# A change to a kernel

A Trainium2 kernel in Tile. Each change is traced through the code before it is run; then its result is given, and at the end why.

## The inputs

From the reference program:

~~~python
kernel_name = 'mk_seq_preln_d1_jaxref_r4_ae8c2d'
_drawn_inputs = setup_inputs
def setup_inputs(seed: int=0):
    np.random.seed(seed)
    _w = jnp.asarray
    def _L0_attn_setup():
        import jax, jax.numpy as jnp
        import numpy as np
        B, N, DIM, H = (2, 512, 256, 16)
        DH = DIM // H
        SCALE = DH ** (-0.5)
        def _rotary_emb(n, d, dtype):
            inv_freq = 1.0 / 10000.0 ** (jnp.arange(0, d, 2, dtype=jnp.float32) / d)
            freqs = jnp.outer(jnp.arange(n, dtype=jnp.float32), inv_freq)
            return jnp.concatenate([freqs, freqs], axis=-1).astype(dtype)
        def _rotate_half(x):
            x1, x2 = jnp.split(x, 2, axis=-1)
            return jnp.concatenate([-x2, x1], axis=-1)
        def _apply_rotary(freqs, t):
            return t * jnp.cos(freqs) + _rotate_half(t) * jnp.sin(freqs)
        key = jax.random.key(seed)
        ks = jax.random.split(key, 4)
        x = jax.random.normal(ks[0], (B, N, DIM), dtype=jnp.float32)
        Wq = jax.random.normal(ks[1], (DIM, DIM), dtype=jnp.float32) * DIM ** (-0.5)
        Wkv = jax.random.normal(ks[2], (DIM, DIM), dtype=jnp.float32) * DIM ** (-0.5)
        Wout = jax.random.normal(ks[3], (DIM, DIM), dtype=jnp.float32) * DIM ** (-0.5)
        bout = jnp.zeros((DIM,), dtype=jnp.float32)
        return {'x': x, 'Wq': Wq, 'Wkv': Wkv, 'Wout': Wout, 'bout': bout}
    _L0_attn_in = _L0_attn_setup()
    def _L0_ffn_setup():
        import jax, jax.numpy as jnp
        import numpy as np
        B, S, D = (4, 1024, 256)
        DD = 4 * D
        N_EXPERTS = 8
        CAPACITY = 1.0
        LN_EPS = 1e-05
        key = jax.random.key(seed)
        ks = jax.random.split(key, 8)
        s1 = 1.0 / np.sqrt(D)
        s2 = 1.0 / np.sqrt(DD)
        return {'x': jax.random.normal(ks[0], (B, S, D), jnp.float32), 'gate_w': jax.random.normal(ks[1], (N_EXPERTS, D), jnp.float32) * 0.02, 'ln_w': jnp.ones((D,), jnp.float32), 'ln_b': jnp.zeros((D,), jnp.float32), 'fc1s': jax.random.normal(ks[2], (N_EXPERTS, DD, D), jnp.float32) * s1, 'b1s': jax.random.normal(ks[3], (N_EXPERTS, DD), jnp.float32) * s1, 'fc2s': jax.random.normal(ks[4], (N_EXPERTS, D, DD), jnp.float32) * s2, 'b2s': jax.random.normal(ks[5], (N_EXPERTS, D), jnp.float32) * s2}
    _L0_ffn_in = _L0_ffn_setup()
    _d = {'L0_attn_x': _L0_attn_in['x'], 'L0_attn_Wq': _L0_attn_in['Wq'], 'L0_attn_Wkv': _L0_attn_in['Wkv'], 'L0_attn_Wout': _L0_attn_in['Wout'], 'L0_attn_bout': _L0_attn_in['bout'], 'L0_ffn_gate_w': _L0_ffn_in['gate_w'], 'L0_ffn_ln_w': _L0_ffn_in['ln_w'], 'L0_ffn_ln_b': _L0_ffn_in['ln_b'], 'L0_ffn_fc1s': _L0_ffn_in['fc1s'], 'L0_ffn_b1s': _L0_ffn_in['b1s'], 'L0_ffn_fc2s': _L0_ffn_in['fc2s'], 'L0_ffn_b2s': _L0_ffn_in['b2s']}
    _x0 = _d['L0_attn_x']
    _d['L0_attn_x'] = jax.random.normal(jax.random.fold_in(jax.random.key(seed), 1), (8, 1024, 256), dtype=_x0.dtype)
    del _x0
    return _d
def setup_inputs(seed=0):
    import zlib
    import numpy as np
    out = dict(_drawn_inputs(seed))
    spreads = {'L0_attn_bout': (0.0, 0.1), 'L0_ffn_ln_w': (1.0, 0.6), 'L0_ffn_ln_b': (0.0, 0.8)}
    factors = {'L0_ffn_b1s': 8.0, 'L0_ffn_b2s': 8.0}
    for name, (base, spread) in spreads.items():
        noise = np.random.default_rng([zlib.crc32(name.encode()), seed]).standard_normal(out[name].shape)
        drawn = base * np.exp(spread * noise) if base else spread * noise
        out[name] = jnp.asarray(drawn.astype(out[name].dtype))
    for name, factor in factors.items():
        out[name] = (out[name] * factor).astype(out[name].dtype)
    return out
~~~

## The kernel

This version passes the check below. Parts that the changes do not touch are left out, as marked.

~~~python
from contextlib import ExitStack
import concourse.bass as bass
import concourse.tile as tile
from concourse import mybir
# ... lines 5 to 10 stand in the diff
ALU = mybir.AluOpType
AX = mybir.AxisListType
PSUM = bass.MemoryType.PSUM
DRAM = bass.MemoryType.DRAM
P = 128
H = 16
DH = 16
HS = 32
EPS = 1e-5
@with_exitstack
def preln_attention_moe_kernel(
    ctx: ExitStack,
    tc: tile.TileContext,
    x: bass.AP,
    wq: bass.AP,
    wkv: bass.AP,
    wout: bass.AP,
    bout: bass.AP,
    gate_t: bass.AP,
    ln_w: bass.AP,
    ln_b: bass.AP,
    fc1_t: bass.AP,
    b1_t: bass.AP,
    fc2_t: bass.AP,
    b2: bass.AP,
    cos_t: bass.AP,
    sin_t: bass.AP,
    out: bass.AP,
):
    nc = tc.nc
    B, N, D = x.shape
    E = gate_t.shape[1]
    FF = fc1_t.shape[2]
    T = N // P
    DC = D // P
    FC = FF // P
    NT = B * T
    K = B * N // E
    KT = K // P
    ROW = D + E
    NG = H // 4
    QW = 512
    assert DC == 2 and T == 8 and N == 2 * QW and K % (4 * P) == 0 and KT <= 8
    const = ctx.enter_context(tc.tile_pool(name="const", bufs=1))
    dram = ctx.enter_context(tc.tile_pool(name="scratch", bufs=1, space=DRAM))
    rows_d = dram.tile([B * N, ROW], F32, name="rows_d")
    out_rows = out.rearrange("b n d -> (b n) d")
    ident = const.tile([P, P], F32, name="ident")
    make_identity(nc, ident)
# ... lines 60 to 96 stand in the diff
        cos = wts.tile([P, T, DH // 2], F32, name="cos")
        nc.scalar.dma_start(cos, cos_t.rearrange("(t p) d -> p t d", p=P))
        sin = wts.tile([P, T, 2, DH // 2], F32, name="sin")
        nc.scalar.dma_start(
            sin.rearrange("p t a d -> p t (a d)"), sin_t.rearrange("(t p) d -> p t d", p=P)
        )
        wo = wts.tile([P, DC, D], F32, name="wo")
        nc.scalar.dma_start(wo, wout.rearrange("(c p) d -> p c d", p=P))
        gate = wts.tile([P, DC, E], F32, name="gate")
# ... lines 106 to 259 stand in the diff
                            lhsT=aoT[:, c, t * P : (t + 1) * P],
                            rhs=wo[:, c, :],
# ... lines 262 to 280 stand in the diff
                        lhsT=xfT[:, c, t * P : (t + 1) * P],
                        rhs=gate[:, c, :],
# ... lines 283 to 340 stand in the diff
    act = ctx.enter_context(tc.tile_pool(name="act", bufs=2))
    hot = ctx.enter_context(tc.tile_pool(name="hot", bufs=2))
    weights = {}
    def load_weights(e):
        w1 = wpool.tile([P, DC, FF], F32, tag="w1", name=f"w1_{e}")
        nc.sync.dma_start(w1, fc1_t[e].rearrange("(c p) f -> p c f", p=P))
        w2 = wpool.tile([P, FC, D], F32, tag="w2", name=f"w2_{e}")
        nc.sync.dma_start(w2, fc2_t[e].rearrange("(c p) d -> p c d", p=P))
        weights[e] = (w1, w2)
    load_weights(0)
    lnw = sel.tile([P, DC], F32, name="lnw")
    nc.scalar.dma_start(lnw, ln_w)
    lnb = sel.tile([P, DC], F32, name="lnb")
    nc.scalar.dma_start(lnb, ln_b)
    b1 = sel.tile([P, E * FC], F32, name="b1")
    nc.scalar.dma_start(b1, b1_t)
    b2b = sel.tile([P, E, D], F32, name="b2b")
    nc.scalar.dma_start(
        b2b.rearrange("p e d -> p (e d)"),
        b2.rearrange("e d -> (e d)").unsqueeze(0).to_broadcast([P, E * D]),
    )
    ones = sel.tile([P, P], F32, name="ones")
    nc.gpsimd.memset(ones, 1.0)
    earlier = sel.tile([P, P], F32, name="earlier")
    nc.gpsimd.affine_select(
        out=earlier, in_=ones, compare_op=ALU.is_gt, fill=0.0, base=0,
        pattern=[[1, P]], channel_multiplier=-1,
    )
    carry = sel.tile([P, 2 * E, NT], F32, name="carry")
    nc.gpsimd.memset(carry, 1.0)
    nc.gpsimd.memset(carry[:, :, 0:1], 0.0)
    lane_i = sel.tile([P, P], I32, name="lane_i")
    nc.gpsimd.iota(lane_i, pattern=[[1, P]], base=0, channel_multiplier=0)
    lane = sel.tile([P, P], BF16, name="lane")
    nc.vector.tensor_copy(lane, lane_i)
    part_i = sel.tile([P, 1], I32, name="part_i")
    nc.gpsimd.iota(part_i, pattern=[[0, 1]], base=0, channel_multiplier=1)
    part = sel.tile([P, 1], F32, name="part")
    nc.vector.tensor_copy(part, part_i)
    with tc.tile_pool(name="ps_sel", bufs=2, space=PSUM) as ps_sel:
        thr = sel.tile([P, E], I32, name="thr")
        nc.vector.memset(thr, 0)
        for bit in range(29, -1, -1):
            cand = it.tile([P, E], I32, tag="cand", name="cand")
            nc.vector.tensor_scalar(cand, thr, 1 << bit, None, ALU.bitwise_or)
            ge = it.tile([P, E, NT], F32, tag="ge", name="ge")
            nc.vector.tensor_tensor(
                ge, scores, cand.bitcast(F32).unsqueeze(2).to_broadcast([P, E, NT]), ALU.is_ge
            )
            cnt = it.tile([P, E], F32, tag="cnt", name="cnt")
            nc.vector.tensor_reduce(cnt, ge, AX.X, ALU.add)
            tot = ps_sel.tile([P, E], F32, tag="tot", name="tot")
            nc.tensor.matmul(tot, lhsT=ones, rhs=cnt, start=True, stop=True)
            keep = it.tile([P, E], I32, tag="keep", name="keep")
            nc.vector.tensor_scalar(
                keep, tot, float(K) - 0.5, float(1 << bit), ALU.is_ge, ALU.mult
            )
            nc.vector.tensor_tensor(thr, thr, keep, ALU.bitwise_or)
        above = sel.tile([P, 2, E, NT], F32, name="above")
        thr_b = thr.bitcast(F32).unsqueeze(2).to_broadcast([P, E, NT])
        nc.vector.tensor_tensor(above[:, 0], scores, thr_b, ALU.is_gt)
        nc.vector.tensor_tensor(above[:, 1], scores, thr_b, ALU.is_equal)
        per_tile = ps_sel.tile([P, 2, E * NT], F32, tag="cum", name="per_tile")
        in_tile = ps_sel.tile([P, 2, E * NT], F32, tag="cum", name="in_tile")
        for s in range(2):
            src = above[:, s].rearrange("p e t -> p (e t)")
            nc.tensor.matmul(per_tile[:, s, :], lhsT=ones, rhs=src, start=True, stop=True)
            nc.tensor.matmul(in_tile[:, s, :], lhsT=earlier, rhs=src, start=True, stop=True)
        pertile = sel.tile([P, 2 * E, NT], F32, name="pertile")
        nc.scalar.copy(
            pertile.rearrange("p r t -> p (r t)"), per_tile.rearrange("p s c -> p (s c)")
        )
        upto = sel.tile([P, 2 * E, NT], F32, name="upto")
        nc.vector.tensor_tensor_scan(
            upto.rearrange("p r t -> p (r t)"),
            carry.rearrange("p r t -> p (r t)"),
            pertile.rearrange("p r t -> p (r t)"),
            0.0,
            ALU.mult,
            ALU.add,
        )
        rank = sel.tile([P, 2 * E, NT], F32, name="rank")
        nc.vector.tensor_tensor(rank, upto, pertile, ALU.subtract)
        rank_f = rank.rearrange("p r t -> p (r t)")
        nc.vector.tensor_tensor(
            rank_f, in_tile.rearrange("p s c -> p (s c)"), rank_f, ALU.add
        )
    n_above = upto[:, 0:E, NT - 1 : NT].to_broadcast([P, E, NT])
    tie_rank = sel.tile([P, E, NT], F32, name="tie_rank")
    nc.vector.tensor_tensor(tie_rank, rank[:, E : 2 * E, :], n_above, ALU.add)
    in_k = sel.tile([P, E, NT], F32, name="in_k")
    nc.vector.tensor_scalar(in_k, tie_rank, float(K) - 0.5, None, ALU.is_lt)
    nc.vector.tensor_tensor(above[:, 1], above[:, 1], in_k, ALU.mult)
    FAR = 64.0 * P
    place = sel.tile([P, E, NT], F32, name="place")
    nc.vector.tensor_scalar(place, rank[:, 0:E, :], FAR, None, ALU.subtract)
    nc.vector.tensor_tensor(place, place, above[:, 0], ALU.mult)
    nc.vector.tensor_scalar(tie_rank, tie_rank, FAR, None, ALU.subtract)
    nc.vector.tensor_tensor(tie_rank, tie_rank, above[:, 1], ALU.mult)
    nc.vector.tensor_tensor(place, place, tie_rank, ALU.add)
    place_i = sel.tile([P, E, NT], I32, name="place_i")
    nc.vector.tensor_scalar(place_i, place, FAR, None, ALU.add)
    part_of = sel.tile([P, 2, E, NT], I32, name="part_of")
    nc.vector.tensor_scalar(part_of[:, 0], place_i, 127, None, ALU.bitwise_and)
    nc.vector.tensor_scalar(part_of[:, 1], place_i, 7, None, ALU.logical_shift_right)
    split = sel.tile([P, 2, E, NT], BF16, name="split")
    nc.vector.tensor_copy(split, part_of)
    ps_t = ctx.enter_context(tc.tile_pool(name="ps_t", bufs=1, space=PSUM))
    ps_h = ctx.enter_context(tc.tile_pool(name="ps_h", bufs=3, space=PSUM))
    ps_o = ctx.enter_context(tc.tile_pool(name="ps_o", bufs=2, space=PSUM))
    ps_i = ctx.enter_context(tc.tile_pool(name="ps_i", bufs=1, space=PSUM))
    def token_list(e):
        low = hot.tile([P, NT, P], BF16, tag="low", name=f"low_{e}")
        nc.vector.tensor_tensor(
            low,
            split[:, 0, e, :].unsqueeze(2).to_broadcast([P, NT, P]),
            lane.unsqueeze(1).to_broadcast([P, NT, P]),
# ... lines 458 to 460 left out
        nc.vector.tensor_tensor(
            high,
            split[:, 1, e, :].unsqueeze(2).to_broadcast([P, NT, KT]),
            lane[:, 0:KT].unsqueeze(1).to_broadcast([P, NT, KT]),
# ... lines 465 to 467 left out
        nc.vector.tensor_scalar(ids[:, :, 0, :], high, part, None, ALU.mult)
        nc.vector.tensor_tensor(
            ids[:, :, 1, :],
            high,
            lane[:, 0:NT].unsqueeze(2).to_broadcast([P, NT, KT]),
            ALU.mult,
# ... lines 474 to 484 left out
        nc.vector.tensor_scalar(base, pi[:, 1, :], float(P), None, ALU.mult)
        idx = it.tile([P, KT], I32, tag="idx", name=f"idx_{e}", bufs=3)
        nc.vector.tensor_tensor(idx, pi[:, 0, :], base, ALU.add)
        return idx
    def gather(e, idx, half):
        g = act.tile([P, 4, ROW], F32, tag="g", name=f"g_{e}_{half}")
        for j in range(4):
            t = 4 * half + j
            nc.gpsimd.indirect_dma_start(
                out=g[:, j, :],
                out_offset=None,
                in_=rows_d[:, :],
# ... lines 497 to 499 left out
    def expert(e, idx, half, g):
        w1, w2 = weights[e]
        pt = ps_t.tile([P, DC, 4, P], F32, tag="pt", name="ps_y")
        for c in range(DC):
            for j in range(4):
                nc.tensor.transpose(pt[:, c, j, :], g[:, j, c * P : (c + 1) * P], ident)
        yT = act.tile([P, DC, 512], F32, tag="yT", name=f"yT_{e}_{half}")
        for c in range(DC):
            nc.vector.tensor_scalar(
                yT[:, c, :],
                pt[:, c].rearrange("p j q -> p (j q)"),
                lnw[:, c : c + 1],
                lnb[:, c : c + 1],
                ALU.mult,
                ALU.add,
            )
        hT = act.tile([P, FC, 512], F32, tag="hT", name=f"hT_{e}_{half}")
        for f in range(FC):
            ph = ps_h.tile([P, 512], F32, tag="ph", name="ps_h")
            for c in range(DC):
                nc.tensor.matmul(
# ... lines 521 to 524 left out
                    stop=(c == DC - 1),
# ... lines 526 to 529 left out
        for j in range(4):
            t = 4 * half + j
            po = ps_o.tile([P, D], F32, tag="po", name="ps_o")
            for f in range(FC):
                nc.tensor.matmul(
                    po,
# ... lines 536 to 540 left out
            o = act.tile([P, D], F32, tag="o", name="o", bufs=4)
            nc.vector.tensor_tensor(o, po, b2b[:, e, :], ALU.add)
            nc.vector.tensor_scalar(o, o, g[:, j, D + e : D + e + 1], None, ALU.mult)
            nc.gpsimd.indirect_dma_start(
# ... lines 545 to 548 left out
                compute_op=ALU.add,
            )
    n_half = KT // 4
    jobs = [(e, half) for e in range(E) for half in range(n_half)]
    lists = {0: token_list(0)}
    gathered = gather(0, lists[0], 0)
    for n, (e, half) in enumerate(jobs):
        if half == 0 and e + 1 < E:
# ... lines 557 to 562 left out
        expert(e, lists[e], half, now)
def _rotary_tables(n, d):
# ... lines 565 to 568 left out
    cos, sin = np.cos(freq).astype(np.float32), np.sin(freq).astype(np.float32)
    return cos, np.concatenate([-sin, sin], axis=1)
def kernel(**inputs):
    import numpy as np
    import concourse.bacc as bacc
    from concourse.bass_utils import run_bass_kernel_spmd
# ... lines 575 to 578 left out
    cos, sin = _rotary_tables(x.shape[1], DH)
    arrays = {
# ... lines 581 to 592 left out
        "cos_t": cos,
# ... lines 594 to 597 left out
    args = [
        nc.dram_tensor(k, v.shape, mybir.dt.from_np(v.dtype), kind="ExternalInput").ap()
        for k, v in arrays.items()
    ]
    args.append(nc.dram_tensor("out_0", x.shape, F32, kind="ExternalOutput").ap())
# ... lines 603 to 606 left out
~~~

## The check

Each version is built for the chip and then run in the instruction-level simulator with its race detector on. The run must end, and the outputs must be finite and agree with the reference within bounds. A version can fail by a data race, a semaphore race, a deadlock, NaN or inf, wrong values, a read of memory that it has not written, or a refusal by the build. The simulator fills memory that was never written with NaN and refuses most reads of bytes that still belong to an earlier tile. Tile gives a tile its slot at its first write; tiles of one tag take their slots in the order in which the code first writes them, while other ready work may be reordered; a deadlock over slots is found when the kernel is built.

## Change 1, to the kernel above

~~~diff
--- before.py
+++ after.py
@@ -5,6 +5,7 @@
 from concourse.masks import make_identity
 from concourse._compat import with_exitstack
 F32 = mybir.dt.float32
+F32R = mybir.dt.float32r
 BF16 = mybir.dt.bfloat16
 I32 = mybir.dt.int32
 AF = mybir.ActivationFunctionType
@@ -60,37 +61,18 @@
     mhalf = const.tile([P, T], F32, name="mhalf")
     nc.gpsimd.memset(mhalf, -0.5)
     scores = const.tile([P, E, NT], F32, name="scores")
-    def layer_stats(pool, src, tag):
-        mv = pool.tile([P, T, 2], F32, tag=f"mv_{tag}", name=f"mv_{tag}")
-        for t in range(T):
-            st = pool.tile([P, nc.vector.BN_STATS_DIM], F32, tag="bnst", name="bnst", bufs=4)
-            nc.vector.bn_stats(st, src[:, t, :])
-            nc.vector.bn_aggr(mv[:, t, :], st)
-        ve = pool.tile([P, T], F32, tag=f"ve_{tag}", name=f"ve_{tag}")
-        nc.vector.tensor_scalar(ve, mv[:, :, 1], EPS, None, ALU.add)
-        rstd = pool.tile([P, T], F32, tag=f"rs_{tag}", name=f"rs_{tag}")
-        nc.gpsimd.tensor_tensor(rstd, ve, mhalf, ALU.pow)
-        return mv, rstd
-    def normalise(dst, src, stats):
-        mv, rstd = stats
-        for t in range(T):
-            nc.vector.tensor_scalar(
-                dst[:, t, :], src[:, t, :], mv[:, t, 0:1], rstd[:, t : t + 1],
-                ALU.subtract, ALU.mult,
-            )
     with ExitStack() as actx:
         wts = actx.enter_context(tc.tile_pool(name="wts", bufs=1))
-        sb = actx.enter_context(tc.tile_pool(name="sb", bufs=2))
+        side = actx.enter_context(tc.tile_pool(name="side", bufs=2))
         one = actx.enter_context(tc.tile_pool(name="one", bufs=1))
+        kq = actx.enter_context(tc.tile_pool(name="kq", bufs=3))
         prob = actx.enter_context(tc.tile_pool(name="prob", bufs=6))
         small = actx.enter_context(tc.tile_pool(name="small", bufs=2))
-        ps = actx.enter_context(tc.tile_pool(name="ps", bufs=3, space=PSUM))
-        ps_av = actx.enter_context(tc.tile_pool(name="ps_av", bufs=2, space=PSUM))
-        xs, qks, outs, grp = {}, {}, {}, {}
-        def load_x(b):
-            xs[b] = sb.tile([P, T, D], F32, tag="x", name=f"x_{b}")
-            nc.sync.dma_start(xs[b], x[b].rearrange("(t p) d -> p t d", p=P))
-        load_x(0)
+        ps_e = actx.enter_context(tc.tile_pool(name="ps_e", bufs=2, space=PSUM))
+        ps_m = actx.enter_context(tc.tile_pool(name="ps_m", bufs=3, space=PSUM))
+        ps_av = actx.enter_context(tc.tile_pool(name="ps_av", bufs=1, space=PSUM))
+        actx.enter_context(tc.manual_schedule())
+        T2 = T // 2
         wqkv = wts.tile([P, DC, 2, D], F32, name="wqkv")
         nc.sync.dma_start(wqkv[:, :, 0, :], wq.rearrange("(c p) d -> p c d", p=P))
         nc.sync.dma_start(wqkv[:, :, 1, :], wkv.rearrange("(c p) d -> p c d", p=P))
@@ -106,154 +88,270 @@
         nc.scalar.dma_start(gate, gate_t.rearrange("(c p) e -> p c e", p=P))
         bo = wts.tile([P, D], F32, name="bo")
         nc.scalar.dma_start(bo, bout.to_broadcast([P, D]))
-        qk_bufs = []
+        VS = DH + 1
+        v_bufs = []
         for i in range(2):
-            t_ = wts.tile([P, T, 2, H, HS], F32, name=f"qk{i}")
-            nc.gpsimd.memset(t_[:, :, :, :, DH:HS], 0.0)
-            nc.gpsimd.memset(t_[:, :, 1, :, DH : DH + 1], 1.0)
-            qk_bufs.append(t_)
-        def transposed(dst, src, c):
-            pt = ps.tile([P, 2, 512], F32, tag="ps", name="ps_t")
-            flat = pt.rearrange("p a b -> p (a b)")
-            for t in range(T):
-                nc.tensor.transpose(flat[:, t * P : (t + 1) * P], src(t, c), ident)
-            nc.scalar.copy(dst, flat)
+            t_ = wts.tile([P, T, H * VS + HS - VS], F32, name=f"v{i}")
+            nc.gpsimd.memset(t_, 1.0)
+            v_bufs.append(t_)
+        blank = wts.tile([P, 2, QW], F32, name="blank")
+        nc.gpsimd.memset(blank, 0.0)
+        top_bufs = []
+        for i in range(2):
+            t_ = wts.tile([P, 2, QW], F32R, name=f"top{i}")
+            nc.gpsimd.tensor_copy(t_, blank)
+            top_bufs.append(t_)
+        ones_f = wts.tile([P, P], F32, name="ones_f")
+        nc.gpsimd.memset(ones_f, 1.0)
+        ones_r = wts.tile([P, P], F32R, name="ones_r")
+        nc.gpsimd.tensor_copy(ones_r, ones_f)
+        halves, outs, grp = {}, {}, {}
+        def row_stats(src, tag):
+            mv = small.tile([P, T2, 2], F32, tag=f"mv_{tag}", name=f"mv_{tag}")
+            for t in range(T2):
+                st = small.tile([P, nc.vector.BN_STATS_DIM], F32, tag="bnst", name="bnst", bufs=4)
+                nc.vector.bn_stats(st, src[:, t, :])
+                nc.vector.bn_aggr(mv[:, t, :], st)
+                if t % 2 == 1:
+                    yield
+            ve = small.tile([P, T2], F32, tag=f"ve_{tag}", name=f"ve_{tag}")
+            nc.gpsimd.tensor_scalar(ve, mv[:, :, 1], EPS, None, ALU.add)
+            rstd = small.tile([P, T2], F32, tag=f"rs_{tag}", name=f"rs_{tag}")
+            nc.gpsimd.tensor_tensor(rstd, ve, mhalf[:, 0:T2], ALU.pow)
+            return mv, rstd
+        def scaled(dst, src, stats):
+            mv, rstd = stats
+            for t in range(T2):
+                nc.gpsimd.tensor_scalar(
+                    dst[:, t, :], src[:, t, :], mv[:, t, 0:1], rstd[:, t : t + 1],
+                    ALU.subtract, ALU.mult,
+                )
+        def transposed(dst, src):
+            pt = ps_m.tile([P, QW], F32, tag="m", name="ps_t")
+            for t in range(T2):
+                nc.tensor.transpose(pt[:, t * P : (t + 1) * P], src(t), ident)
+            nc.scalar.copy(dst, pt)
         def prologue(b):
-            xt = xs[b]
-            xn = sb.tile([P, T, D], F32, tag="n", name=f"xn_{b}")
-            normalise(xn, xt, layer_stats(small, xt, "a"))
-            for t in range(T):
-                nc.gpsimd.tensor_tensor(xt[:, t, :], xt[:, t, :], bo, ALU.add)
-            xnT = one.tile([P, DC, N], F32, tag="T", name=f"xnT_{b}")
-            for c in range(DC):
-                transposed(xnT[:, c, :], lambda t, c: xn[:, t, c * P : (c + 1) * P], c)
-            qk = qks[b] = qk_bufs[b % 2]
-            for t2 in range(T // 2):
-                pp = ps.tile([P, 2, 512], F32, tag="ps", name="ps_p")
-                for i in range(2):
-                    t = 2 * t2 + i
+            vt = v_bufs[b % 2]
+            q_d = dram.tile([2, D, 4, QW], F32, tag="q_d", name=f"q_d{b}", bufs=2)
+            k_d = dram.tile([D, 4, N], F32, tag="k_d", name=f"k_d{b}", bufs=2)
+            halves[b] = (q_d, k_d)
+            xts = []
+            for hf in range(2):
+                xt = side.tile([P, T2, D], F32, tag="x", name=f"x_{b}_{hf}")
+                nc.sync.dma_start(
+                    xt, x[b, hf * QW : (hf + 1) * QW, :].rearrange("(t p) d -> p t d", p=P)
+                )
+                xts.append(xt)
+                if hf == 0:
+                    yield
+                    yield
+                xt = xts[hf]
+                stats = yield from row_stats(xt, "a")
+                xn = side.tile([P, T2, D], F32, tag="n", name=f"xn_{b}_{hf}")
+                scaled(xn, xt, stats)
+                yield
+                yield
+                xnT = side.tile([P, DC, QW], F32, tag="T", name=f"xnT_{b}_{hf}")
+                for c in range(DC):
+                    transposed(xnT[:, c, :], lambda t: xn[:, t, c * P : (c + 1) * P])
+                    yield
+                qk = one.tile([P, T2, 2, D], F32, tag="qk", name=f"qk_{b}_{hf}")
+                for j in range(T2):
+                    t = T2 * hf + j
+                    pp = ps_m.tile([P, QW], F32, tag="m", name="ps_p")
                     for c in range(DC):
                         nc.tensor.matmul(
-                            pp[:, i, :],
-                            lhsT=xnT[:, c, t * P : (t + 1) * P],
+                            pp,
+                            lhsT=xnT[:, c, j * P : (j + 1) * P],
                             rhs=wqkv[:, c].rearrange("p a d -> p (a d)"),
                             start=(c == 0),
                             stop=(c == DC - 1),
                         )
-                for i in range(2):
-                    t = 2 * t2 + i
+                    pe = side.tile([P, 2 * D], F32, tag="pe", name="pe")
+                    nc.scalar.copy(pe, pp)
                     hd = DH // 2
-                    v = pp[:, i, :].rearrange("p (h a d) -> p h a d", a=2, d=hd)
-                    dst = qk[:, t].rearrange("p s h d -> p (s h) d")[:, :, 0:DH]
-                    dst4 = dst.rearrange("p h (a d) -> p h a d", a=2)
-                    c4 = cos[:, t, :].unsqueeze(1).unsqueeze(1).to_broadcast([P, 2 * H, 2, hd])
-                    nc.vector.tensor_tensor(dst4, v, c4, ALU.mult)
-                    u = small.tile([P, 2 * H, DH], F32, tag="u", name="u")
+                    v4 = pe.rearrange("p (h a d) -> p h a d", a=2, d=hd)
+                    u = side.tile([P, 2 * H, DH], F32, tag="u", name="u")
                     for a in range(2):
                         s3 = sin[:, t, a, :].unsqueeze(1).to_broadcast([P, 2 * H, hd])
-                        nc.vector.tensor_tensor(
-                            u[:, :, a * hd : (a + 1) * hd], v[:, :, 1 - a, :], s3, ALU.mult
+                        nc.gpsimd.tensor_tensor(
+                            u[:, :, a * hd : (a + 1) * hd], v4[:, :, 1 - a, :], s3, ALU.mult
                         )
-                    nc.gpsimd.tensor_tensor(dst, dst, u, ALU.add)
-            outs[b] = one.tile([P, T, D], F32, tag="ao", name=f"ao_{b}")
-        def group_transpose(i, side, tag):
+                    c4 = cos[:, t, :].unsqueeze(1).unsqueeze(1).to_broadcast([P, 2 * H, 2, hd])
+                    nc.gpsimd.tensor_tensor(v4, v4, c4, ALU.mult)
+                    nc.gpsimd.tensor_tensor(
+                        qk[:, j].rearrange("p a d -> p (a d)"),
+                        pe,
+                        u.rearrange("p h d -> p (h d)"),
+                        ALU.add,
+                    )
+                    kd = vt[:, t, 0 : H * VS].rearrange("p (h d) -> p h d", d=VS)[:, :, 0:DH]
+                    nc.gpsimd.tensor_copy(kd, qk[:, j, 1, :].rearrange("p (h d) -> p h d", d=DH))
+                    yield
+                yield
+                yield
+                for c in range(DC):
+                    for s in range(2):
+                        full = side.tile([P, QW], F32, tag="full", name="full")
+                        transposed(full, lambda j: qk[:, j, s, c * P : (c + 1) * P])
+                        hi = side.tile([P, QW], F32R, tag="hi", name="hi")
+                        nc.gpsimd.tensor_copy(hi, full)
+                        lo = side.tile([P, QW], F32R, tag="lo", name="lo")
+                        nc.gpsimd.tensor_tensor(lo, full, hi.bitcast(F32), ALU.subtract)
+                        rows = slice(c * P, (c + 1) * P)
+                        for part, src_t in enumerate((hi, lo)):
+                            if s == 0:
+                                dst = q_d[hf, rows, 2 * part : 2 * part + 2, :]
+                            else:
+                                dst = k_d[rows, part::2, hf * QW : (hf + 1) * QW]
+                            nc.sync.dma_start(
+                                dst,
+                                src_t.bitcast(F32).unsqueeze(1).to_broadcast([P, 2, QW]),
+                            )
+                        yield
+            outs[b] = side.tile([P, T, D], F32, tag="ao", name=f"ao_{b}")
+        def load_keys(i):
             b, g = divmod(i, NG)
-            qk = qks[b]
-            dst = sb.tile([P, N], F32, tag=tag, name=f"{tag}_{i}")
-            transposed(
-                dst,
-                lambda t, g: qk[:, t, side, 4 * g : 4 * g + 4, :].rearrange("p h d -> p (h d)"),
-                g,
-            )
-            return dst
-        def begin_group(i):
-            grp[i] = {"q": group_transpose(i, 0, "q1"), "k": group_transpose(i, 1, "kT")}
-        def row_max(i, step):
+            k = kq.tile([P, 2, N], F32R, tag="k", name=f"k_{i}")
+            for pair in range(2):
+                d0 = DH * (4 * g + 2 * pair)
+                nc.sync.dma_start(
+                    k.bitcast(F32)[:, pair, :],
+                    halves[b][1][d0 : d0 + 2 * DH].rearrange("d j n -> (d j) n"),
+                )
+            grp[i] = {"k": k, "q": []}
+        def load_queries(i, hf):
             b, g = divmod(i, NG)
-            t, half = divmod(step, 2)
-            q, k = grp[i]["q"], grp[i]["k"]
-            if half == 0:
-                grp[i]["nm"] = small.tile([P, 2, 4], F32, tag="nm", name="nm", bufs=4)
+            q = kq.tile([P, 2, QW], F32R, tag="q", name=f"q_{i}_{hf}", bufs=4)
+            for pair in range(2):
+                d0 = DH * (4 * g + 2 * pair)
+                nc.sync.dma_start(
+                    q.bitcast(F32)[:, pair, :],
+                    halves[b][0][hf, d0 : d0 + 2 * DH].rearrange("d j n -> (d j) n"),
+                )
+            grp[i]["q"].append(q)
+        def row_max(i, step, h):
+            t, kh = divmod(step, 2)
+            k, q = grp[i]["k"], grp[i]["q"][t // T2]
+            if step % T == 0 and h == 0:
+                grp[i]["nm"] = small.tile([P, 2, 4, T2], F32, tag="nm", name="nm")
+            pt = ps_m.tile([P, QW], F32, tag="m", name="ps_x")
+            r, j = 64 * (h % 2), t % T2
+            nc.tensor.matmul(
+                pt,
+                lhsT=q[r : r + 64, h // 2, j * P : (j + 1) * P],
+                rhs=k[r : r + 64, h // 2, kh * QW : (kh + 1) * QW],
+                start=True,
+                stop=True,
+            )
+            nc.vector.tensor_reduce(
+                grp[i]["nm"][:, kh, h, j : j + 1], pt, AX.X, ALU.max, negate=True
+            )
+        def lay_max(i, hf):
             nm = grp[i]["nm"]
-            pts = [ps.tile([P, 2, QW], F32, tag="ps", name=f"ps_m{pair}") for pair in range(2)]
+            both = small.tile([P, 4, T2], F32, tag="both", name="both")
+            nc.vector.tensor_tensor(both, nm[:, 0], nm[:, 1], ALU.min)
+            parts = small.tile([P, 4, 2, T2], F32R, tag="parts", name="parts")
+            nc.gpsimd.tensor_copy(parts[:, :, 0, :], both)
+            nc.gpsimd.tensor_tensor(
+                parts[:, :, 1, :], both, parts[:, :, 0, :].bitcast(F32), ALU.subtract
+            )
+            yield
+            yield
+            pt = ps_m.tile([P, QW], F32, tag="m", name="ps_l")
+            nc.tensor.transpose(
+                pt[0 : 8 * T2, 0:P],
+                parts.bitcast(F32).rearrange("p h s t -> p (h s t)"),
+                ident,
+            )
+            rows = small.tile([8 * T2, P], F32, tag="mrows", name="mrows")
+            nc.scalar.copy(rows, pt[0 : 8 * T2, 0:P])
+            top = top_bufs[(2 * i + hf) % 2]
             for h in range(4):
-                nc.tensor.matmul(
-                    pts[h // 2][:, h % 2, :],
-                    lhsT=q[HS * h : HS * h + DH, t * P : (t + 1) * P],
-                    rhs=k[HS * h : HS * h + DH, half * QW : (half + 1) * QW],
-                    start=True,
-                    stop=True,
-                )
-            for pair in range(2):
-                nc.vector.tensor_reduce(
-                    nm[:, half, 2 * pair : 2 * pair + 2], pts[pair], AX.X, ALU.max, negate=True
-                )
-            if half == 1:
-                dst = qks[b][:, t, 0, 4 * g : 4 * g + 4, DH : DH + 1].rearrange("p h o -> p (h o)")
-                nc.vector.tensor_tensor(dst, nm[:, 0, :], nm[:, 1, :], ALU.min)
-        def end_max(i):
-            grp[i]["q"] = group_transpose(i, 0, "q2")
-        def score_exp(i, half, kt):
-            q, k = grp[i]["q"], grp[i]["k"]
-            pts = [ps.tile([P, 2, QW], F32, tag="ps", name=f"ps_s{pair}") for pair in range(2)]
+                for part in range(2):
+                    r = 64 * (h % 2) + part
+                    nc.sync.dma_start(
+                        top.bitcast(F32)[r : r + 1, h // 2, :],
+                        rows[T2 * (2 * h + part) : T2 * (2 * h + part + 1), :],
+                    )
+        def score_exp(i, half, kt, pair):
+            k, q = grp[i]["k"], grp[i]["q"][half]
+            top = top_bufs[half]
+            pt = ps_e.tile([P, 2, QW], F32, tag="e", name="ps_s")
+            for first in (True, False):
+                for a in range(2):
+                    r = 64 * a
+                    nc.tensor.matmul(
+                        pt[:, a, :],
+                        lhsT=k[r : r + 64, pair, kt * P : (kt + 1) * P]
+                        if first
+                        else ones_r[r : r + 64, :],
+                        rhs=q[r : r + 64, pair, :] if first else top[r : r + 64, pair, :],
+                        start=first,
+                        stop=not first,
+                    )
+            e = prob.tile([P, 2, QW], F32, tag="e", name="e")
+            nc.scalar.activation(
+                e.rearrange("p h q -> p (h q)"),
+                pt.rearrange("p h q -> p (h q)"),
+                AF.Exp,
+                scale=DH**-0.5,
+            )
+            return e
+        def weigh_values(i, half, kt, es):
+            b, g = divmod(i, NG)
+            if kt == 0:
+                grp[i]["av"] = ps_av.tile([P, QW], F32, tag="av", name="ps_av")
+            pa = grp[i]["av"]
             for h in range(4):
-                r = HS * h
-                nc.tensor.matmul(
-                    pts[h // 2][:, h % 2, :],
-                    lhsT=k[r : r + DH + 1, kt * P : (kt + 1) * P],
-                    rhs=q[r : r + DH + 1, half * QW : (half + 1) * QW],
-                    start=True,
-                    stop=True,
-                )
-            es = []
-            for pair in range(2):
-                e = prob.tile([P, 2, QW], F32, tag="e", name="e")
-                nc.scalar.activation(
-                    e.rearrange("p h q -> p (h q)"),
-                    pts[pair].rearrange("p h q -> p (h q)"),
-                    AF.Exp,
-                    scale=DH**-0.5,
-                )
-                es.append(e)
-            return es
-        def weigh_values(i, kt, es, pa):
-            b, g = divmod(i, NG)
-            for h in range(4):
+                c = VS * (4 * g + h)
                 nc.tensor.matmul(
                     pa[HS * h : HS * (h + 1), :],
-                    lhsT=qks[b][:, kt, 1, 4 * g + h, :],
+                    lhsT=v_bufs[b % 2][:, kt, c : c + HS],
                     rhs=es[h // 2][:, h % 2, :],
                     start=(kt == 0),
                     stop=(kt == T - 1),
                 )
+            if kt == T - 1:
+                urgent.append(divide(i, half, pa))
         def divide(i, half, pa):
             b, g = divmod(i, NG)
-            nq = QW // P
             av = small.tile([P, QW], F32, tag="av_sb", name="av_sb")
-            nc.vector.tensor_copy(av, pa)
-            pt = ps.tile([P, nq, 4, HS], F32, tag="ps", name="ps_d")
-            for t in range(nq):
+            nc.scalar.copy(av, pa)
+            yield
+            pt = ps_m.tile([P, T2, 4, HS], F32, tag="m", name="ps_d")
+            for t in range(T2):
                 nc.tensor.transpose(
                     pt[:, t].rearrange("p h d -> p (h d)"), av[:, t * P : (t + 1) * P], ident
                 )
-            rden = small.tile([P, nq, 4, 1], F32, tag="rden", name="rden")
+            rden = small.tile([P, T2, 4, 1], F32, tag="rden", name="rden")
             nc.vector.reciprocal(rden, pt[:, :, :, DH : DH + 1])
-            dst = outs[b][:, nq * half : nq * (half + 1), 4 * g * DH : 4 * (g + 1) * DH]
+            dst = outs[b][:, T2 * half : T2 * (half + 1), 4 * g * DH : 4 * (g + 1) * DH]
             nc.vector.tensor_tensor(
                 dst.rearrange("p t (h d) -> p t h d", h=4),
                 pt[:, :, :, 0:DH],
-                rden.to_broadcast([P, nq, 4, DH]),
+                rden.to_broadcast([P, T2, 4, DH]),
                 ALU.mult,
             )
-        def epilogue(b):
-            xt, ao = xs[b], outs[b]
-            aoT = one.tile([P, DC, N], F32, tag="T", name=f"aoT_{b}")
+        def epilogue(b, hf):
+            ao = outs[b]
+            tok = slice(hf * QW, (hf + 1) * QW)
+            xt = side.tile([P, T2, D], F32, tag="x", name=f"xr_{b}_{hf}")
+            nc.sync.dma_start(xt, x[b, tok, :].rearrange("(t p) d -> p t d", p=P))
+            nc.gpsimd.tensor_tensor(
+                xt, xt, bo.unsqueeze(1).to_broadcast([P, T2, D]), ALU.add
+            )
+            aoT = side.tile([P, DC, QW], F32, tag="T", name=f"aoT_{b}_{hf}")
             for c in range(DC):
-                transposed(aoT[:, c, :], lambda t, c: ao[:, t, c * P : (c + 1) * P], c)
-            for t4 in range(T // 4):
-                po = ps.tile([P, 4, D], F32, tag="ps", name="ps_o")
-                for j in range(4):
-                    t = 4 * t4 + j
+                transposed(
+                    aoT[:, c, :], lambda t: ao[:, T2 * hf + t, c * P : (c + 1) * P]
+                )
+                yield
+            for t2 in range(T2 // 2):
+                po = ps_m.tile([P, 2, D], F32, tag="m", name="ps_o")
+                for j in range(2):
+                    t = 2 * t2 + j
                     for c in range(DC):
                         nc.tensor.matmul(
                             po[:, j, :],
@@ -262,19 +360,25 @@
                             start=(c == 0),
                             stop=(c == DC - 1),
                         )
-                sl = xt[:, 4 * t4 : 4 * t4 + 4, :]
+                sl = xt[:, 2 * t2 : 2 * t2 + 2, :]
                 nc.vector.tensor_tensor(sl, po, sl, ALU.add)
-            xf = sb.tile([P, T, D], F32, tag="n", name=f"xf_{b}")
-            normalise(xf, xt, layer_stats(small, xt, "b"))
+                yield
+            stats = yield from row_stats(xt, "b")
+            xf = side.tile([P, T2, D], F32, tag="n", name=f"xf_{b}_{hf}")
+            scaled(xf, xt, stats)
             nc.gpsimd.tensor_tensor(xt, xt, xf, ALU.add)
-            nc.sync.dma_start(out[b].rearrange("(t p) d -> p t d", p=P), xt)
-            rows = one.tile([P, T, ROW], F32, tag="rows", name=f"rows_{b}")
-            normalise(rows[:, :, 0:D], xf, layer_stats(small, xf, "c"))
-            xfT = one.tile([P, DC, N], F32, tag="T", name=f"xfT_{b}")
+            nc.sync.dma_start(out[b, tok, :].rearrange("(t p) d -> p t d", p=P), xt)
+            yield
+            yield
+            stats = yield from row_stats(xf, "c")
+            rows = side.tile([P, T2, ROW], F32, tag="rows", name=f"rows_{b}_{hf}")
+            scaled(rows[:, :, 0:D], xf, stats)
+            xfT = side.tile([P, DC, QW], F32, tag="T", name=f"xfT_{b}_{hf}")
             for c in range(DC):
-                transposed(xfT[:, c, :], lambda t, c: xf[:, t, c * P : (c + 1) * P], c)
-            pl = ps_av.tile([P, T, E], F32, tag="av", name="ps_l")
-            for t in range(T):
+                transposed(xfT[:, c, :], lambda t: xf[:, t, c * P : (c + 1) * P])
+                yield
+            pl = ps_m.tile([P, T2, E], F32, tag="m", name="ps_g")
+            for t in range(T2):
                 for c in range(DC):
                     nc.tensor.matmul(
                         pl[:, t, :],
@@ -283,58 +387,92 @@
                         start=(c == 0),
                         stop=(c == DC - 1),
                     )
-            lm = small.tile([P, T], F32, tag="lm", name="lm")
+            lm = small.tile([P, T2], F32, tag="lm", name="lm")
             nc.vector.tensor_reduce(lm, pl, AX.X, ALU.max)
-            z = small.tile([P, T, E], F32, tag="z", name="z")
+            z = small.tile([P, T2, E], F32, tag="z", name="z")
             nc.vector.tensor_tensor(
-                z, pl, lm.unsqueeze(2).to_broadcast([P, T, E]), ALU.subtract
+                z, pl, lm.unsqueeze(2).to_broadcast([P, T2, E]), ALU.subtract
             )
             nc.scalar.activation(z, z, AF.Exp)
-            sm = small.tile([P, T], F32, tag="sm", name="sm")
+            yield
+            sm = small.tile([P, T2], F32, tag="sm", name="sm")
             nc.vector.tensor_reduce(sm, z, AX.X, ALU.add)
-            rs = small.tile([P, T], F32, tag="rsm", name="rsm")
+            rs = small.tile([P, T2], F32, tag="rsm", name="rsm")
             nc.vector.reciprocal(rs, sm)
             sc = rows[:, :, D:ROW]
-            nc.vector.tensor_tensor(sc, z, rs.unsqueeze(2).to_broadcast([P, T, E]), ALU.mult)
-            nc.gpsimd.tensor_copy(
-                scores[:, :, b * T : (b + 1) * T].rearrange("p e t -> p t e"), sc
-            )
+            nc.vector.tensor_tensor(sc, z, rs.unsqueeze(2).to_broadcast([P, T2, E]), ALU.mult)
+            t0 = b * T + hf * T2
+            nc.gpsimd.tensor_copy(scores[:, :, t0 : t0 + T2].rearrange("p e t -> p t e"), sc)
             nc.sync.dma_start(
-                rows_d[b * N : (b + 1) * N, :].rearrange("(t p) d -> p t d", p=P), rows
-            )
-        prologue(0)
-        begin_group(0)
-        for step in range(2 * T):
-            row_max(0, step)
-        end_max(0)
+                rows_d[t0 * P : (t0 + T2) * P, :].rearrange("(t p) d -> p t d", p=P), rows
+            )
+        urgent, queue = [], []
+        def piece():
+            for gen in list(urgent):
+                if next(gen, urgent) is urgent:
+                    urgent.remove(gen)
+            while queue:
+                if next(queue[0], queue) is queue:
+                    queue.pop(0)
+                else:
+                    break
+        def drain():
+            while urgent or queue:
+                piece()
+        queue.append(prologue(0))
+        drain()
+        load_keys(0)
+        load_queries(0, 0)
+        load_queries(0, 1)
+        load_keys(1)
+        load_queries(1, 0)
         n_groups = B * NG
-        for i in range(n_groups):
+        before = None
+        starting = None
+        for i in range(-1, n_groups):
             b, g = divmod(i, NG)
-            if g == 1 and b + 1 < B:
-                load_x(b + 1)
-            if g == NG - 2 and b + 1 < B:
-                prologue(b + 1)
-            if i + 1 < n_groups:
-                begin_group(i + 1)
-            before = None
+            if i >= 0:
+                if g == 0 and b + 1 < B:
+                    starting = prologue(b + 1)
+                    queue.append(starting)
+                if g == 1 and b > 0:
+                    queue.append(epilogue(b - 1, 1))
+                if i + 1 < n_groups:
+                    load_queries(i + 1, 1)
+                if i + 2 < n_groups:
+                    while g == NG - 2 and starting in queue:
+                        piece()
+                    load_keys(i + 2)
             for step in range(2 * T):
                 half, kt = divmod(step, T)
-                if kt == 0:
-                    pa = ps_av.tile([P, QW], F32, tag="av", name="ps_av")
-                es = score_exp(i, half, kt)
+                if i == n_groups - 1 and step == T + 2:
+                    queue.append(epilogue(b, 0))
+                if i >= 0 and step == T and i + 2 < n_groups:
+                    load_queries(i + 2, 0)
+                es = []
+                if i >= 0:
+                    es.append(score_exp(i, half, kt, 0))
                 if i + 1 < n_groups:
-                    row_max(i + 1, step)
+                    row_max(i + 1, step, 0)
+                if i >= 0:
+                    es.append(score_exp(i, half, kt, 1))
+                if i + 1 < n_groups:
+                    row_max(i + 1, step, 1)
                 if before is not None:
-                    weigh_values(i, *before)
-                    if kt == 0:
-                        divide(i, half - 1, before[2])
-                before = (kt, es, pa)
-            weigh_values(i, *before)
-            divide(i, half, pa)
-            if i + 1 < n_groups:
-                end_max(i + 1)
-            if g == NG - 1:
-                epilogue(b)
+                    weigh_values(*before)
+                before = (i, half, kt, es) if i >= 0 else None
+                if i + 1 < n_groups:
+                    row_max(i + 1, step, 2)
+                    row_max(i + 1, step, 3)
+                    if kt == T - 1:
+                        urgent.append(lay_max(i + 1, half))
+                piece()
+                if i >= 0 and g == NG - 1 and step == T + 2 and b + 1 < B:
+                    queue.append(epilogue(b, 0))
+        weigh_values(*before)
+        drain()
+        queue.append(epilogue(B - 1, 1))
+        drain()
     wpool = ctx.enter_context(tc.tile_pool(name="wpool", bufs=2))
     sel = ctx.enter_context(tc.tile_pool(name="sel", bufs=1))
     it = ctx.enter_context(tc.tile_pool(name="it", bufs=2))
~~~

### Trace

1. The diff, hunk by hunk.
   - Header: adds `F32R`.
   - Pools: drops `layer_stats`, `normalise` and `sb`. Adds `side` (2), `kq` (3), `ps_e` (2 slots of 4 KiB), `ps_m` (3 of 2 KiB) and `tc.manual_schedule()`, and cuts `ps_av` from 2 to 1.
   - Constants: `v0/v1` [P,8,287], `blank`, `top0/top1` F32R, `ones_r` F32R.
   - Prologue: becomes a generator. Rotated q and k are split into `hi` and `lo` and written to DRAM tiles `q_d`, `k_d`.
   - `load_keys`, `load_queries`, `row_max`, `lay_max`: new 64-row operands, and the maximum laid into `top`.
   - `score_exp`, `weigh_values`, `divide`: two accumulating matmuls per score bank; one `av` bank.
   - `epilogue(b, hf)`: half a batch at a time, with x loaded again.
   - Driver: `urgent`, `queue`, `piece`, group loop from -1.

2. Space. PSUM: `ps_e` takes 2 x 2 banks, `ps_m` 3, `ps_av` 1: exactly 8. SBUF per partition: `wts` about 40 KiB (v 18,368 B, top 8,192, blank 4,096, wqkv 4,096); `side` 2 x 34,944 B; `one` 8 KiB; `kq` 24,576 + 16,384 B; `prob` 24,576 B; `small` under 10 KiB; constants under 4 KiB. The sum is about 195 KiB against roughly 208 KiB, so it fits with margin.

3. Do the split products pair correctly? For q, `2 * part : 2 * part + 2` gives j = hi, hi, lo, lo. For k, `part::2` gives j = hi, lo, hi, lo. The four products are hi·hi, hi·lo, lo·hi, lo·lo, the full product. `d0 = DH * (4 * g + 2 * pair)` with 32 dims x 4 gives 128 rows; head a owns rows 64a to 64a+63, matching `r = 64 * a` and, in `row_max`, `64 * (h % 2)` with `h // 2`. Rounding of both parts leaves an error near fp32 size.

4. Does `top` hold the right maximum? `nm` is the negated maximum, and `ALU.min` over both key halves gives -max. `parts` transposes to row 8h + 4s + t; `rows[T2 * (2 * h + part) : T2 * (2 * h + part + 1), :]` takes 4 x 128 values in query order. They land in rows r and r+1 of `top`; the other 62 rows keep the zeros from `nc.gpsimd.tensor_copy(t_, blank)`. With `ones_r` the product adds -max to each key. A rounding error there is constant per query and cancels in the division. The DMA has destination [1,512] and source [4,128]: equal element counts, different shapes. Whether the builder takes that is not printed, and the Trainium skill does not say.

5. `top` reuse. `(2 * i + hf) % 2` is just hf. At group i, step 7, `lay_max(i+1, 0)` is queued after `score_exp(i, 0, 7, ...)`. Its pieces run at steps 7, 8 and 9, and the first read is at step 0 of group i+1. For hf = 1 they run at step 15, then steps 0 and 1 of the next group; the read comes at step 8. Generators start late, so is `nm` already replaced? The first `piece()` comes in the same step, before the next `step % T == 0` allocation. That closes it.

6. Rotation of `kq`. Keys 0 and 1 load first, key 2 at i=0, filling 3 slots. Key 3 at i=1 takes key 0's slot, last read at i=0, step 15. Queries (0,0), (0,1), (1,0), then (1,1) fill 4. (2,0) at i=0, step 8 replaces (0,0), last used at step 7. (2,1) at i=1 replaces (0,1), last used at i=0, step 15. Each list entry exists before `grp[i]["q"][t // T2]` indexes it: half 1 of group i+1 is loaded at the head of group i. No slot waits on a later reader.

7. Slot waits in PSUM under program order. The last `weigh_values` of a half runs one step late, at step 8, and appends `divide`; that step's `piece()` issues `nc.scalar.copy(av, pa)`; step 9 first writes the new `av`. One bank therefore suffices. Every `ps_m` tile is filled and fully read with no `yield` between. Each `ps_e` tile is read by its own `activation` before the next pair is written. `prob` needs about 4 of its 6 slots.

8. PSUM bank conflicts between row tiles. In `score_exp`, a=0 and a=1 write `pt[:, 0, :]` and `pt[:, 1, :]`, each 2 KiB, hence different banks; each bank's second matmul uses the same rows r. In `row_max` each head has its own `ps_m` bank, and reuse follows the vector read. The Trainium skill's PSUM page forbids different row tiles in one bank at once; that never occurs here. `first_mm` clears only its own bank. In `weigh_values` the four groups sit in four quadrants.

9. Values. `VS` = 17: c is at most 17·15 = 255, and c+32 = 287 equals the width. Column 16 keeps the 1.0 of `nc.gpsimd.memset(t_, 1.0)`, giving the denominator; columns past it are neighbouring heads, finite and unused. Is `v_bufs` overwritten early? Prologue b+1 writes the buffer of b-1; the last read is `weigh_values` at step 0 of batch b's first group, ahead of `piece()`.

10. Queue order. Prologue(b+1) joins at g=0, behind any remainder of epilogue(b-1,0). At g=2 `while g == NG - 2 and starting in queue: piece()` finishes it before `load_keys` reads `halves[b+1]`. `side` tags cannot interleave, as the queue advances only its head. Slots of `ao`: epilogue(b-1,1), queued at g=1 and about 14 pieces long, ends well before batch b+1 first writes its `ao`. Epilogue(b,0) starts at step 10 or 11; `divide` of half 0 finished at step 9. `q_d`/`k_d` of batch b-1 had all their loads issued before prologue(b+1) starts.

11. Edges. i=-1 gives b=-1, g=3, but every use of b is under `i >= 0`. At the end `weigh_values(*before)`, `drain()`, `epilogue(B - 1, 1)`, `drain()` leave nothing unrun. Rows and scores of all 64 tiles are written through `t0 = b * T + hf * T2`.

12. Operand legality. GpSimd reads only SBUF: `pe` is an ACT copy of `pp`. Vector instructions have at most one PSUM tensor. `hi`, `lo`, `parts`, `ones_r` and the zeros of `top` are produced as F32R. `k`, `q` and two `top` rows arrive by DMA through `bitcast(F32)`, so SP performs no cast, which the skill's DMA page reserves for GpSimd. The bytes were already rounded. Whether the builder traces rounding through DRAM is not printed.

13. Weighing. No race, slot cycle or wrong index was found. Residual risks are the build's view of F32R operands filled by DMA, the [4,128] to [1,512] copy, and small score differences reaching the top-K choice. The riskiest new access is the `top` row rewrite; the third piece of `lay_max` falling after the half's last `score_exp` closes it. The forecast is a pass.

Verdict before the run: it passes the check (chance of passing: 77 in 100).

### Result

The version passed the check. It also gave the right result on a Trainium2 chip.

## Why change 1 passed

A near version deadlocked:

~~~text
DeadlockException: Deadlock detected!
Tile ps_x_787 (needed by I-788, InstMatmult from kernel.py::246) is waiting for a slot of tag 'm' of pool 'ps_m' (bufs=3); all of that tag's slots are held by ps_x_767, ps_x_777, ps_x_784.
Tile q_2_0_639 (needed by I-641, InstDMACopy from kernel.py::232) is waiting for a slot of tag 'q' of pool 'kq' (bufs=4); all of that tag's slots are held by q_0_0_397, q_0_1_406, q_1_0_412, q_1_1_421.
If the tiles on a line above must be live at the same time, raise bufs= for their tag or give some of them another tag.
  line 746, in kernel: with tile.TileContext(nc) as tc:
~~~

From that version to this one (the hunks that bear on the fault; 6 others are left out):

~~~diff
--- before.py
+++ after.py
@@ -200,41 +200,36 @@
                         lo = side.tile([P, QW], F32R, tag="lo", name="lo")
                         nc.gpsimd.tensor_tensor(lo, full, hi.bitcast(F32), ALU.subtract)
+                        rows = slice(c * P, (c + 1) * P)
                         for part, src_t in enumerate((hi, lo)):
                             if s == 0:
-                                dst = q_d[8 * c : 8 * c + 8, hf, part]
+                                dst = q_d[hf, rows, 2 * part : 2 * part + 2, :]
                             else:
-                                dst = k_d[8 * c : 8 * c + 8, part, :, hf * QW : (hf + 1) * QW]
+                                dst = k_d[rows, part::2, hf * QW : (hf + 1) * QW]
                             nc.sync.dma_start(
-                                dst, src_t.bitcast(F32).rearrange("(h d) n -> h d n", d=DH)
+                                dst,
+                                src_t.bitcast(F32).unsqueeze(1).to_broadcast([P, 2, QW]),
                             )
                         yield
             outs[b] = side.tile([P, T, D], F32, tag="ao", name=f"ao_{b}")
-        def load_group(i):
+        def load_keys(i):
             b, g = divmod(i, NG)
-            q_d, k_d = halves[b]
             k = kq.tile([P, 2, N], F32R, tag="k", name=f"k_{i}")
-            qs = []
-            for hf in range(2):
-                q = kq.tile([P, 2, QW], F32R, tag="q", name=f"q_{i}_{hf}", bufs=4)
-                qs.append(q)
-                for h in range(4):
-                    r = 64 * (h % 2)
-                    if hf == 0:
-                        nc.sync.dma_start(
-                            k.bitcast(F32)[r : r + 64, h // 2, :].rearrange(
-                                "(r p) n -> r p n", r=2
-                            ),
-                            k_d[4 * g + h]
-                            .rearrange("s d n -> (s d) n")
-                            .unsqueeze(0)
-                            .to_broadcast([2, 2 * DH, N]),
-                        )
-                    nc.sync.dma_start(
-                        q.bitcast(F32)[r : r + 64, h // 2, :].rearrange(
-                            "(s r d) n -> s r d n", s=2, r=2
-                        ),
-                        q_d[4 * g + h, hf].unsqueeze(1).to_broadcast([2, 2, DH, QW]),
-                    )
-            grp[i] = {"k": k, "q": qs}
+            for pair in range(2):
+                d0 = DH * (4 * g + 2 * pair)
+                nc.sync.dma_start(
+                    k.bitcast(F32)[:, pair, :],
+                    halves[b][1][d0 : d0 + 2 * DH].rearrange("d j n -> (d j) n"),
+                )
+            grp[i] = {"k": k, "q": []}
+        def load_queries(i, hf):
+            b, g = divmod(i, NG)
+            q = kq.tile([P, 2, QW], F32R, tag="q", name=f"q_{i}_{hf}", bufs=4)
+            for pair in range(2):
+                d0 = DH * (4 * g + 2 * pair)
+                nc.sync.dma_start(
+                    q.bitcast(F32)[:, pair, :],
+                    halves[b][0][hf, d0 : d0 + 2 * DH].rearrange("d j n -> (d j) n"),
+                )
+            grp[i]["q"].append(q)
         def row_max(i, step, h):
             t, kh = divmod(step, 2)
@@ -421,29 +422,32 @@
         queue.append(prologue(0))
         drain()
-        load_group(0)
-        load_group(1)
+        load_keys(0)
+        load_queries(0, 0)
+        load_queries(0, 1)
+        load_keys(1)
+        load_queries(1, 0)
         n_groups = B * NG
         before = None
+        starting = None
         for i in range(-1, n_groups):
             b, g = divmod(i, NG)
             if i >= 0:
                 if g == 0 and b + 1 < B:
-                    queue.append(prologue(b + 1))
-                if g < NG - 2 and i > 0:
-                    load_group(i + 2)
-                if i == 0:
-                    load_group(2)
-                if g == NG - 2 and b + 1 < B:
-                    while halves.get(b + 1) is None or queue[0:1] and queue[0].__name__ == "prologue":
-                        piece()
-                    load_group(i + 2)
-                if g == NG - 1 and b + 1 < B:
-                    load_group(i + 2)
+                    starting = prologue(b + 1)
+                    queue.append(starting)
                 if g == 1 and b > 0:
                     queue.append(epilogue(b - 1, 1))
+                if i + 1 < n_groups:
+                    load_queries(i + 1, 1)
+                if i + 2 < n_groups:
+                    while g == NG - 2 and starting in queue:
+                        piece()
+                    load_keys(i + 2)
             for step in range(2 * T):
                 half, kt = divmod(step, T)
                 if i == n_groups - 1 and step == T + 2:
                     queue.append(epilogue(b, 0))
+                if i >= 0 and step == T and i + 2 < n_groups:
+                    load_queries(i + 2, 0)
                 es = []
                 if i >= 0:
~~~

The likeliest break was the four-slot `q` tag. In this version each load is written after the last reader of the tile it displaces. `load_queries(i + 2, 0)` stands at `step == T`, after `score_exp(0, 0, 7, ...)`, the last reader of `q_0_0`. `load_queries(i + 1, 1)` stands at the head of group 1, after group 0's step 15, so `q_2_1` displaces a finished `q_0_1`.

The near version called `load_group(2)` at the head of i=0, so both q tiles came before group 0's score matmuls. The message shows `q_2_0_639` waiting while `q_0_0`, `q_0_1`, `q_1_0` and `q_1_1` hold every slot.

The other half is `ps_x_787`, a row_max tile with all three `ps_m` slots held. The likely link (the message does not print it): under `manual_schedule()` the sync queue keeps written order, so prologue(1)'s x load sits behind the blocked q load. `bn_stats` then waits for x, the `row_max` reductions queue behind it on Vector, `ps_m` stays full, and the matmuls that would free `q_0_0` never issue.

The rule drawn from the message and the code, for a manual schedule: a tile's slot must not depend on a reader written later that itself needs, directly or through other engines, the blocked write or work behind it on its queue. The version passed and was right on the chip.

The trace in hindsight. The forecast was right. Step 6 decided it: its slot table for `q` and `k`, ending in "No slot waits on a later reader", recounts correctly. It does not follow the blocked load on through the sync and Vector queues, which is likely how the near version's cycle closed.

Three false details. Step 5 puts the last two pieces of `lay_max` for hf = 1 at steps 0 and 1 of the next group. Where that group has g = 2 and `starting` is still queued, the `while` at its head calls `piece()` before step 0 and advances them there; after group 0 and group 1's 32 steps `prologue(1)` still has 3 of its 35 pieces left. That is still after the old `top` reads of step 15 and before the new ones of step 8. Step 9: "columns past it are neighbouring heads" fails for head 15, where columns 272 to 286 are the memset 1.0. Step 12: "two `top` rows arrive by DMA"; `r = 64 * (h % 2) + part` gives four partitions: 0, 1, 64 and 65. None changes an outcome.

The pass settles two open doubts: the builder takes the [4,128] to [1,512] copy and the F32R operands loaded through `bitcast(F32)`.

To carry over. When loads are moved ahead under a manual schedule, list for each tag which tile every new load displaces, and check that this tile's last reader is written before the load; then see what sits behind that load on its queue.
